# A change to a kernel

A Trainium2 kernel in raw Bass. Each change is traced through the code before it is run; then its result is given, and at the end why.

## The inputs

From the reference program:

~~~python
kernel_name = 'mk_seq_preln_d1_jaxref_r4_557a3c'
_drawn_inputs = setup_inputs
def setup_inputs(seed: int=0):
    np.random.seed(seed)
    _w = jnp.asarray
    def _L0_attn_setup():
        import jax, jax.numpy as jnp
        import numpy as np
        EMBED_DIM = 256
        N_HEADS = 16
        HEAD_DIM = EMBED_DIM // N_HEADS
        MAX_REL = 128
        B, S = (4, 256)
        key = jax.random.key(seed)
        ks = jax.random.split(key, 10)
        sc = 1.0 / np.sqrt(EMBED_DIM)
        return {'q': jax.random.normal(ks[0], (B, S, EMBED_DIM), jnp.float32), 'Wq': jax.random.normal(ks[1], (EMBED_DIM, EMBED_DIM), jnp.float32) * sc, 'bq': jax.random.normal(ks[2], (EMBED_DIM,), jnp.float32) * 0.02, 'Wk': jax.random.normal(ks[3], (EMBED_DIM, EMBED_DIM), jnp.float32) * sc, 'bk': jax.random.normal(ks[4], (EMBED_DIM,), jnp.float32) * 0.02, 'Wv': jax.random.normal(ks[5], (EMBED_DIM, EMBED_DIM), jnp.float32) * sc, 'bv': jax.random.normal(ks[6], (EMBED_DIM,), jnp.float32) * 0.02, 'Wo': jax.random.normal(ks[7], (EMBED_DIM, EMBED_DIM), jnp.float32) * sc, 'bo': jax.random.normal(ks[8], (EMBED_DIM,), jnp.float32) * 0.02, 'rel_table': jax.random.normal(ks[9], (2 * MAX_REL + 1, HEAD_DIM), jnp.float32) * 0.02}
    _L0_attn_in = _L0_attn_setup()
    def _L0_ffn_setup():
        import jax, jax.numpy as jnp
        import numpy as np
        E, H, I = (8, 256, 1024)
        B, S = (4, 512)
        key = jax.random.key(seed)
        k0, k1, k2, k3 = jax.random.split(key, 4)
        s = 0.02
        return {'hidden_states': jax.random.normal(k0, (B, S, H), dtype=jnp.float32), 'w1': jax.random.normal(k1, (E, H, I), dtype=jnp.float32) * s, 'b1': jnp.zeros((E, I), dtype=jnp.float32), 'w2': jax.random.normal(k2, (E, I, H), dtype=jnp.float32) * s, 'b2': jnp.zeros((E, H), dtype=jnp.float32), 'wr': jax.random.normal(k3, (H, E), dtype=jnp.float32) * s, 'br': jnp.zeros((E,), dtype=jnp.float32)}
    _L0_ffn_in = _L0_ffn_setup()
    _d = {'L0_attn_q': _L0_attn_in['q'], 'L0_attn_Wq': _L0_attn_in['Wq'], 'L0_attn_bq': _L0_attn_in['bq'], 'L0_attn_Wk': _L0_attn_in['Wk'], 'L0_attn_bk': _L0_attn_in['bk'], 'L0_attn_Wv': _L0_attn_in['Wv'], 'L0_attn_bv': _L0_attn_in['bv'], 'L0_attn_Wo': _L0_attn_in['Wo'], 'L0_attn_bo': _L0_attn_in['bo'], 'L0_attn_rel_table': _L0_attn_in['rel_table'], 'L0_ffn_w1': _L0_ffn_in['w1'], 'L0_ffn_b1': _L0_ffn_in['b1'], 'L0_ffn_w2': _L0_ffn_in['w2'], 'L0_ffn_b2': _L0_ffn_in['b2'], 'L0_ffn_wr': _L0_ffn_in['wr'], 'L0_ffn_br': _L0_ffn_in['br']}
    _x0 = _d['L0_attn_q']
    _d['L0_attn_q'] = jax.random.normal(jax.random.fold_in(jax.random.key(seed), 1), (2, 2048, 256), dtype=_x0.dtype)
    del _x0
    return _d
def setup_inputs(seed=0):
    import zlib
    import numpy as np
    out = dict(_drawn_inputs(seed))
    spreads = {'L0_ffn_b1': (0.0, 0.409), 'L0_ffn_b2': (0.0, 0.1), 'L0_ffn_br': (0.0, 0.1)}
    factors = {'L0_attn_bq': 24.828, 'L0_attn_bk': 64.0, 'L0_attn_rel_table': 8.0}
    for name, (base, spread) in spreads.items():
        noise = np.random.default_rng([zlib.crc32(name.encode()), seed]).standard_normal(out[name].shape)
        drawn = base * np.exp(spread * noise) if base else spread * noise
        out[name] = jnp.asarray(drawn.astype(out[name].dtype))
    for name, factor in factors.items():
        out[name] = (out[name] * factor).astype(out[name].dtype)
    return out
~~~

## The kernel

This version passes the check below. Parts that the changes do not touch are left out, as marked.

~~~python
import concourse.bass as bass
from concourse import mybir
from contextlib import ExitStack
fp32 = mybir.dt.float32
bf16 = mybir.dt.bfloat16
fp16 = mybir.dt.float16
i32 = mybir.dt.int32
u32 = mybir.dt.uint32
ALU = mybir.AluOpType
ACT = mybir.ActivationFunctionType
AX = mybir.AxisListType
ds = bass.ds
P = 128
B, S, E = 2, 2048, 256
H, D = 16, 16
MAXREL = 128
NREL = 2 * MAXREL + 1
N = B * S
NT = N // P
ST = S // P
BH = B * H
NE, FI = 8, 1024
EPS = 1e-5
Q_PARTS = ("h", "m", "l", "h", "m", "h")
K_PARTS = ("h", "h", "h", "m", "m", "l")
PR = len(Q_PARTS) * D
R_LEFT, R_MAX, R_RIGHT = PR, PR + 3, PR + 5
QR = PR + 8
EXT = S // 4 - 1
VC = 32
EC = 4 * P
NC_ = N // EC
SLOT_TILES = NT + NE - 1
SLOTS = (SLOT_TILES + 1) * P
def sem_wait(eng, sem, value):
    if isinstance(value, int) and value <= 0:
        return
    eng.wait_ge(sem, value)
def wait_apart(eng, sem, value, tick):
    sem_wait(eng, sem, value)
    eng.sem_inc(tick, 1)
def rounds(eng, n, body):
    body(0)
    if n > 1:
        with eng.Fori(1, n) as i:
            body(i)
def project(nc, io, hbm):
    with ExitStack() as ctx:
        sb = lambda n, s, d=fp32: ctx.enter_context(nc.sbuf_tensor(n, s, d))
        sem = lambda n: ctx.enter_context(nc.semaphore(n))
# ... lines 51 to 65 left out
        v = sb("p_v", [P, 2, H, 4, VC])
        relt = sb("p_relt", [D, NREL])
        rele = sb("p_rele", [D, EXT + 1])
        relz = sb("p_relz", [D, P])
# ... lines 70 to 73 left out
        pt = ctx.enter_context(nc.psum_tensor("p_pt", [P, 2, EC], fp32))
        pq = ctx.enter_context(nc.psum_tensor("p_pq", [P, 2, EC], fp32))
        pk = ctx.enter_context(nc.psum_tensor("p_pk", [P, 2, EC], fp32))
        pv = ctx.enter_context(nc.psum_tensor("p_pv", [P, 4, E], fp32))
# ... lines 78 to 91 left out
        STORES = 2 * 6 * 2 + 1
        with nc.Block() as block:
            @block.sync
            def _(sp):
                def load(k, c):
                    sp.dma_start(x[:, k], x_h[:, ds(c, 1)].rearrange("p c t e -> p (c t) e")).then_inc(x_in[k], 16)
# ... lines 98 to 105 left out
                def stores(i):
                    for k in range(2):
                        c = 2 * i + k
                        for n, split, rows in (("q", q_split, Q_PARTS), ("k", k_split, K_PARTS)):
                            for w, need in (("h", 1), ("m", 3), ("l", 4)):
                                sp.wait_ge(split, 4 * c + need)
                                for r, which in enumerate(rows):
                                    if which == w:
# ... lines 114 to 119 left out
                def loads(i):
                    for k in range(2):
                        sp.wait_ge(xn_done, 8 * i + 4 * k + 4)
                        load(k, 2 * i + k + 2)
# ... lines 124 to 132 left out
            def _(pool):
# ... lines 134 to 169 left out
                for r, w in enumerate(K_PARTS):
                    pool.dma_start(hbm["rel"][D * r:D * r + D, :], relp[w][:]).then_inc(rel_stored, 16)
                pool.wait_ge(rel_stored, 16 * len(K_PARTS))
                pool.wait_ge(flags_stored, 16 * (QR - PR + SLOTS // (8 * P)))
            @block.scalar
            def _(act):
                act.wait_ge(weights_in, 96)
                act.activation(bk4[:], bk[:], ACT.Copy, scale=D ** -0.5).then_inc(bk4_done, 1)
                act.wait_ge(bk4_done, 1)
                act.wait_ge(eps_done, 1)
                def chunk(i):
                    for k in range(2):
# ... lines 182 to 184 left out
                        act.wait_ge(turned, c + 1)
                        act.activation(xt[:, k], pt[:], ACT.Copy).then_inc(xt_done, 1)
                        act.wait_ge(q_done, c + 1)
                        sem_wait(act, q_split, i * 8 + 4 * k - 4)
# ... lines 189 to 222 left out
            def _(dve):
                dve.memset(eps[:], EPS).then_inc(eps_done, 1)
                dve.memset(relz[:], 0.0).then_inc(rel_done, 1)
                def norm(k, c):
# ... lines 227 to 236 left out
                    for t in range(4):
                        dve.tensor_scalar(xn[:, k, t], x[:, k, t], mv[:, k, t, 0:1], rs[:, k, t:t + 1],
                                          ALU.subtract, ALU.mult).then_inc(xn_done, 1)
                def split(k, i):
                    c = 2 * i + k
                    f, r = full["q"][:, k], rest["q"]
# ... lines 243 to 259 left out
                edge = MAXREL - 1
                dve.tensor_copy(rele[:, edge:edge + NREL], relt[:]).then_inc(rel_done, 1)
                dve.tensor_scalar(rele[:, 0:edge], relz[:, 0:edge], relt[:, 0:1], None, ALU.add).then_inc(rel_done, 1)
                dve.tensor_scalar(rele[:, edge + NREL:EXT + 1], relz[:, 0:EXT + 1 - edge - NREL],
                                  relt[:, NREL - 1:NREL], None, ALU.add).then_inc(rel_done, 1)
                dve.wait_ge(rel_done, 4)
                dve.tensor_copy(relp["h"][:], rele[:]).then_inc(rel_done, 1)
# ... lines 267 to 274 left out
                def chunk(i):
                    for k in range(2):
                        norm(k, 2 * i + k)
                    for k in range(2):
                        split(k, i)
                rounds(dve, NC_ // 2, chunk)
def scratch(nc):
    def dram(name, shape, dt):
        return nc.dram_tensor(name, shape, dt, kind="Internal").ap()
    return {
        "q": dram("q_stack", [H, QR, N], bf16),
        "k": dram("k_stack", [H, QR, N], bf16),
        "v": dram("v_blocks", [H, P, NT, VC], fp32),
        "rel": dram("rel_stack", [PR, EXT + 1], bf16),
        "x1": dram("x_attended", [N, E], fp32),
        "xn": dram("x_normal", [N, E], fp32),
# ... lines 291 to 293 left out
def far(nc, hbm, ctxn):
    with ExitStack() as ctx:
        sb = lambda n, s, d=fp32: ctx.enter_context(nc.sbuf_tensor(n, s, d))
        sem = lambda n: ctx.enter_context(nc.semaphore(n))
        def row_units(j):
            tiles = [i for i in range(ST) if abs(i - j) > 1]
            n = len(tiles)
            cuts = [round(x * n / 4) for x in range(5)]
            return [tiles[a:b] for a, b in zip(cuts, cuts[1:])]
        def runs(tiles, brk):
            out = []
            for at, i in enumerate(tiles):
                if out and out[-1][0] + out[-1][1] == i and not brk(i):
                    out[-1] = (out[-1][0], out[-1][1] + 1, out[-1][2])
                else:
                    out.append((i, 1, at))
            return out
        ROWT = ST - 2
        NU = 4 * ST
        ident = sb("f_ident", [P, P])
        rel = sb("f_rel", [PR, EXT + 1], bf16)
        q = sb("f_q", [QR, B, S], bf16)
        kl = sb("f_kl", [QR, B, S], bf16)
        kr = sb("f_kr", [QR, B, S], bf16)
        v = sb("f_v", [P, B, ST, VC])
        mq, mk = sb("f_mq", [PR, B, S], bf16), sb("f_mk", [PR, B, S], bf16)
        pb = [sb(f"f_p{i}", [P, ROWT * P]) for i in range(2)]
        os = sb("f_os", [P, 4, P])
        top, top_all, top_rel = sb("f_top", [P, B, 4, ST]), sb("f_top_all", [P, B, ST]), sb("f_top_rel", [P, B, ST])
        terms = sb("f_terms", [P, B, 3, ST])
        GR = 3 * ST
        rest = sb("f_rest", [GR, P])
        part = {w: sb(f"f_t{w}", [GR, B, P], bf16) for w in "hml"}
        sc = [ctx.enter_context(nc.psum_tensor(f"f_sc{i}", [P, 4 * P], fp32)) for i in range(2)]
        m = [ctx.enter_context(nc.psum_tensor(f"f_m{i}", [P, 512], fp32)) for i in range(4)]
        o = ctx.enter_context(nc.psum_tensor("f_o", [P, 4, P], fp32))
        ot = ctx.enter_context(nc.psum_tensor("f_ot", [P, 4, P], fp32))
        ident_done, ones_done, rel_in = sem("f_ident_done"), sem("f_ones_done"), sem("f_rel_in")
        stacks_in, guards_in, m_in, stored = ([sem(f"f_{n}{k}") for k in range(B)] for n in ("in", "guards_in", "m_in", "stored"))
        scored, exps, summed, os_done, turned, ctx_done = (sem(f"f_{n}") for n in ("scored", "exps", "summed", "os_d", "turned", "ctx_d"))
        tick_pe, tick_sp = sem("f_tick_pe"), sem("f_tick_sp")
        to_take, taken, guard_done, guard_turned, split = (
            sem(f"f_{n}") for n in ("to_take", "taken", "guard_d", "guard_turned", "split_d"))
        steps = [st for j in range(ST) for st in [("keys", j, x) for x in range(4)] + [("rel", j, 0)]]
        step_of = {st: i for i, st in enumerate(steps)}
        STEPS = len(steps)
        RING = 4
        reads_before = lambda i: i + sum(kind == "rel" for kind, *_ in steps[:i])
        READS = reads_before(STEPS)
        def heads(body):
            def passes(eng):
                body(None, 0, 0, None)
                body(None, 1, 1, 0)
                for k in range(B):
                    body(k, k, k + 2, k + 1)
                with eng.Fori(1, H - 1) as h:
                    for k in range(B):
                        body(2 * h + k, k, 2 * h + k + 2, 2 * h + k + 1)
                body(BH - 2, 0, None, BH - 1)
                body(BH - 1, 1, None, None)
            return passes
        def rounds_of(pair, k):
            return pair // 2 + 1 if isinstance(pair, int) else (pair - k) // 2 + 1
        with nc.Block() as block:
            @block.sync
            def _(sp):
                flat = lambda ap: ap.rearrange("r h t -> r (h t)")
                at = lambda n, rows, h, k: flat(hbm[n].rearrange("h r t -> r h t")[rows, ds(h, 1), k * S:(k + 1) * S])
                def load_m(h, k):
                    sp.dma_start(mq[:, k], at("q", slice(0, PR), h, k)).then_inc(m_in[k], 16)
                    sp.dma_start(mk[:, k], at("k", slice(0, PR), h, k)).then_inc(m_in[k], 16)
                def load_far(h, k):
                    sp.dma_start(kl[0:PR, k], at("k", slice(0, PR), h, k)).then_inc(stacks_in[k], 16)
                    sp.dma_start(kr[0:PR, k], at("k", slice(0, PR), h, k)).then_inc(stacks_in[k], 16)
                    sp.dma_start(q[0:PR, k], at("q", slice(0, PR), h, k)).then_inc(stacks_in[k], 16)
                    sp.dma_start(v[:, k], hbm["v"].rearrange("h p t c -> p h t c")[:, ds(h, 1), k * ST:(k + 1) * ST]
                                 .rearrange("p h t c -> p (h t) c")).then_inc(stacks_in[k], 16)
                def guards(h, k, pair):
                    wait_apart(sp, split, 4 * pair + 4, tick_sp)
                    for a, row, parts in ((0, R_LEFT, "hml"), (1, R_MAX, "hm"), (2, R_RIGHT, "hml")):
                        for y, w in enumerate(parts):
                            to = hbm["q"][ds(h, 1), row + y, k * S:(k + 1) * S].rearrange("h (t x) -> (h t) x", x=P)
                            sp.dma_start(to, part[w][a * ST:(a + 1) * ST, k]).then_inc(stored[k], 16)
                    wait_apart(sp, stored[k], 16 * GUARD_DMAS * (h + 1), tick_sp)
                    sp.dma_start(q[PR:QR, k], at("q", slice(PR, QR), h, k)).then_inc(guards_in[k], 16)
                GUARD_DMAS = 8
                sp.dma_start(rel[:], hbm["rel"]).then_inc(rel_in, 16)
                load_m(0, 0)
                load_m(0, 1)
                load_far(0, 0)
                sp.wait_ge(to_take, STEPS)
                load_m(1, 0)
                guards(0, 0, 0)
                def during(h, k, m_next=True, far_next=True):
                    n = 2 * h + k
                    nk, nh = 1 - k, h + k
                    if m_next:
                        wait_apart(sp, to_take, STEPS * (n + 2), tick_sp)
                        load_m(nh + 1, nk)
                    if far_next:
                        wait_apart(sp, summed, ST * n, tick_sp)
                        load_far(nh, nk)
                        guards(nh, nk, n + 1)
# ... lines 397 to 407 left out
            def _(pool):
                make_ident(pool, ident, ident_done)
            @block.tensor
            def _(pe):
# ... lines 412 to 414 left out
                def scores(n, k, j, x):
                    u = 4 * j + x
                    sem_wait(pe, exps, NU * n + u - 1)
                    for i, w, place in runs(row_units(j)[x], lambda i: False):
                        side = kl if j < i else kr
                        mm = pe.matmul(sc[u % 2][:, place * P:(place + w) * P], side[:, k, j * P:(j + 1) * P],
                                       q[:, k, i * P:(i + w) * P], start=True, stop=True)
                    mm.then_inc(scored, 1)
                def products(n, k, j):
                    pe.wait_ge(exps, NU * n + 4 * j + 4)
                    if j == 0:
                        sem_wait(pe, os_done, n)
                    for i, w, place in runs([i for i in range(ST) if abs(i - j) > 1], lambda i: i % 4 == 0):
                        g, c = i // 4, i % 4
                        mm = pe.matmul(o[32 * g:32 * g + 32, c:c + w], v[:, k, j], pb[j % 2][:, place * P:(place + w) * P],
                                       start=j == 0, stop=True, skip_group_check=True)
                    mm.then_inc(summed, 1)
                def turn(n):
                    pe.wait_ge(os_done, n + 1)
                    if not isinstance(n, int) or n < BH - 1:
                        sem_wait(pe, split, 4 * (n + 1) + 2)
                    sem_wait(pe, ctx_done, n)
                    for c in range(4):
                        mm = pe.transpose(ot[:, c], os[:, c], ident[:])
                    mm.then_inc(turned, 1)
                def turn_guards(g, k, n):
                    if n is not None:
                        sem_wait(pe, ctx_done, n)
                    wait_apart(pe, guard_done, 2 * g + 2, tick_pe)
                    pe.transpose(ot[0:GR, 0], terms[:, k].rearrange("p a t -> p (a t)"), ident[:])\
                        .then_inc(guard_turned, 1)
                def step(g, k, st):
                    i = step_of[st]
                    kind, t, quarter = st
                    sem_wait(pe, taken, READS * (g - 1) + reads_before(i - RING + 1 + STEPS) if i < RING else READS * g + reads_before(i - RING + 1))
                    if kind == "keys":
                        mm = pe.matmul(m[i % RING][:], mq[:, k, t * P:(t + 1) * P], mk[:, k, quarter * 512:(quarter + 1) * 512], start=True, stop=True)
                    else:
                        mm = pe.matmul(m[i % RING][:, 0:NREL], mq[:, k, t * P:(t + 1) * P],
                                       rel[:, MAXREL - 1:MAXREL - 1 + NREL], start=True, stop=True)
                    mm.then_inc(to_take, 1)
                def body(n, k, g, gs):
                    if n is not None:
                        pe.wait_ge(stacks_in[k], 64 * rounds_of(n, k))
                        pe.wait_ge(guards_in[k], 16 * rounds_of(n, k))
                    if g is not None:
                        pe.wait_ge(m_in[k], 32 * rounds_of(g, k))
                    for j in range(ST):
                        def keys_steps(*quarters):
                            if g is not None:
                                for x in quarters:
                                    step(g, k, ("keys", j, x))
                        if n is not None:
                            scores(n, k, j, 0)
                            if j == 1 and not (isinstance(n, int) and n == 0):
                                turn(n - 1)
                            if j == 4 and gs is not None:
                                turn_guards(gs, 1 - k, n)
                        elif j == 4 and gs is not None:
                            turn_guards(gs, 1 - k, n)
                        keys_steps(0, 1)
                        if n is not None:
                            scores(n, k, j, 1)
                            if j:
                                products(n, k, j - 1)
                            elif not (isinstance(n, int) and n == 0):
                                products(n - 1, 1 - k, ST - 1)
                            scores(n, k, j, 2)
                        keys_steps(2, 3)
                        if n is not None:
                            scores(n, k, j, 3)
                        if g is not None:
                            step(g, k, ("rel", j, 0))
                heads(body)(pe)
                products(BH - 1, 1, ST - 1)
                turn(BH - 1)
            @block.scalar
            def _(act):
                def copy_sums(n):
                    act.wait_ge(summed, ST * n + ST)
                    sem_wait(act, turned, n)
                    act.activation(os[:], o[:], ACT.Copy).then_inc(os_done, 1)
                def body(n, k, g, gs):
                    for j in range(ST):
                        if n is not None:
                            sem_wait(act, summed, ST * n + j - 1)
                        at = 0
                        for x in range(4):
                            if n is not None:
                                u = 4 * j + x
                                w = len(row_units(j)[x]) * P
                                act.wait_ge(scored, NU * n + u + 1)
                                act.activation(pb[j % 2][:, at:at + w], sc[u % 2][:, 0:w], ACT.Exp).then_inc(exps, 1)
                                at += w
                        if j == 0 and n is not None and not (isinstance(n, int) and n == 0):
                            copy_sums(n - 1)
                heads(body)(act)
                copy_sums(BH - 1)
            @block.vector
            def _(dve):
                dve.memset(kl[PR:QR], 0.0).then_inc(ones_done, 1)
                dve.memset(kr[PR:QR], 1.0).then_inc(ones_done, 1)
                dve.wait_ge(ones_done, 2)
                dve.memset(kl[PR:R_RIGHT], 1.0).then_inc(ones_done, 1)
                dve.memset(kr[PR:R_MAX], 0.0).then_inc(ones_done, 1)
                def step(g, k, st):
                    i = step_of[st]
                    kind, t, quarter = st
                    dve.wait_ge(to_take, STEPS * g + i + 1)
                    if kind == "keys":
                        dve.tensor_reduce(top[:, k, quarter, t:t + 1], m[i % RING][:], AX.X, ALU.max).then_inc(taken, 1)
                    else:
                        dve.tensor_reduce(top_rel[:, k, t:t + 1], m[i % RING][:, 0:NREL], AX.X, ALU.max).then_inc(taken, 1)
                        dve.tensor_copy(terms[:, k, 0:3:2, t], m[i % RING][:, 0:NREL:NREL - 1]).then_inc(taken, 1)
                def guard(g, k, stage):
                    if stage == 0:
                        dve.wait_ge(taken, READS * g + READS)
                        dve.tensor_reduce(top_all[:, k], top[:, k].rearrange("p q t -> p t q"), AX.X, ALU.max).then_inc(guard_done, 1)
                    else:
                        dve.wait_ge(guard_done, 2 * g + 1)
                        dve.scalar_tensor_tensor(out=terms[:, k, 1], in0=top_all[:, k], scalar=-1.0, in1=top_rel[:, k],
                                                 op0=ALU.mult, op1=ALU.subtract).then_inc(guard_done, 1)
                def split_guard(g, k, stage):
                    h, mid, low = (part[w][:, k] for w in "hml")
                    if stage == 0:
                        dve.wait_ge(guard_turned, g + 1)
                        sem_wait(dve, stored[k], 128 * (rounds_of(g, k) - 1))
                        dve.tensor_copy(h, ot[0:GR, 0]).then_inc(split, 1)
                        return
                    dve.wait_ge(split, 4 * g + stage)
                    if stage == 1:
                        dve.tensor_tensor(rest[:], ot[0:GR, 0], h, ALU.subtract).then_inc(split, 1)
                    elif stage == 2:
                        dve.tensor_copy(mid, rest[:]).then_inc(split, 1)
                    else:
                        dve.tensor_tensor(low, rest[:], mid, ALU.subtract).then_inc(split, 1)
                def sums(h, k, n):
                    dve.wait_ge(turned, n + 1)
                    c = ctxn[:, ds(h, 1), k].rearrange("p h (g c) x -> p (h g) c x", c=4)
                    dve.tensor_copy(c, ot[:].rearrange("p c (g x) -> p g c x", g=4)[:, :, :, 0:D + 1]).then_inc(ctx_done, 1)
                def body(n, k, g, gs):
                    if g is not None:
                        sem_wait(dve, guard_turned, g - 1)
                    for j in range(ST):
                        if g is not None:
                            for x in range(4):
                                step(g, k, ("keys", j, x))
                                if x == 1 and j == 0 and gs is not None:
                                    guard(gs, 1 - k, 0)
                            step(g, k, ("rel", j, 0))
                        elif j == 0 and gs is not None:
                            guard(gs, 1 - k, 0)
                        if j == 0 and gs is not None:
                            guard(gs, 1 - k, 1)
                        if j == 2 and n is not None and not (isinstance(n, int) and n == 0):
                            prev = (n - 1) // 2 if isinstance(n, int) else ((n - k) // 2 if k else (n - 2) // 2)
                            sums(prev, 1 - k, n - 1)
                        if gs is not None and 5 <= j <= 8:
                            split_guard(gs, 1 - k, j - 5)
                heads(body)(dve)
                sums(H - 1, 1, BH - 1)
                dve.wait_ge(ctx_done, BH)
def near(nc, hbm, ctxn):
    with ExitStack() as ctx:
        sb = lambda n, s, d=fp32: ctx.enter_context(nc.sbuf_tensor(n, s, d))
        sem = lambda n: ctx.enter_context(nc.semaphore(n))
        ident = sb("n_ident", [P, P])
        rel = sb("n_rel", [PR, EXT + 1], bf16)
        kw = [sb(f"n_k{i}", [QR, H, B, 3 * P], bf16) for i in range(2)]
        qw = [sb(f"n_q{i}", [QR, H, B, P], bf16) for i in range(2)]
        vw = [sb(f"n_v{i}", [P, H, B, 3, VC]) for i in range(2)]
        HALF = P // 2
        HB, QB = BH // 2, HALF // 2
        pb = [sb(f"n_p{i}", [P, 2, 2, 2, HB, QB]) for i in range(2)]
        G = BH // 4
        os = sb("n_os", [P, G, P])
        sc = ctx.enter_context(nc.psum_tensor("n_sc", [P, 2, 2, HB, QB], fp32))
        o = ctx.enter_context(nc.psum_tensor("n_o", [P, G, P], fp32))
        ot = ctx.enter_context(nc.psum_tensor("n_ot", [P, G, P], fp32))
# ... lines 594 to 596 left out
        DMAS = 6
        SLOTS_OF = lambda edge: (1, 2) if edge == 0 else (0, 1) if edge == 1 else (0, 1, 2)
        first_step = lambda I: 0 if isinstance(I, int) and I == 0 else 3 * I - 1
        first_pb = lambda buf, edge: 1 if edge is None and buf == 0 else 0
        def tiles(eng, body):
            body(0, 0, 0)
            with eng.Fori(0, ST // 2 - 1) as i:
                for j in range(2):
                    body(2 * i + 1 + j, (1 + j) % 2, None)
            body(ST - 1, 1, 1)
        with nc.Block() as block:
            @block.sync
            def _(sp):
                def load(I, buf, edge):
                    lo = 1 if edge == 0 else 0
                    w = 2 if edge in (0, 1) else 3
                    t0 = I - 1 + lo
                    for b in range(B):
                        sp.dma_start(kw[buf][:, :, b, lo * P:(lo + w) * P],
                                     hbm["k"].rearrange("h r t -> r h t")[:, :, ds(t0 * P + b * S, w * P)]).then_inc(tile_in[buf], 16)
                        sp.dma_start(qw[buf][:, :, b],
                                     hbm["q"].rearrange("h r t -> r h t")[:, :, ds(I * P + b * S, P)]).then_inc(tile_in[buf], 16)
                        sp.dma_start(vw[buf][:, :, b, lo:lo + w],
                                     hbm["v"].rearrange("h p t c -> p h t c")[:, :, ds(t0 + b * ST, w)]).then_inc(tile_in[buf], 16)
                sp.dma_start(rel[:], hbm["rel"]).then_inc(rel_in, 16)
                load(0, 0, 0)
                load(1, 1, None)
                def next_load(I, buf, edge):
                    sp.wait_ge(summed, first_step(I - 1))
                    load(I, buf, edge)
# ... lines 627 to 632 left out
            def _(pool):
                pool.memset(ident[:], 0.0).then_inc(ident_done, 1)
                pool.wait_ge(ident_done, 1)
                pool.affine_select(out=ident[:], in_=ident[:], compare_op=ALU.not_equal, fill=1.0, base=0,
                                   pattern=[[-1, P]], channel_multiplier=1).then_inc(ident_done, 1)
            @block.tensor
            def _(pe):
                pe.wait_ge(ident_done, 2)
                pe.wait_ge(rel_in, 16)
                def scores(buf, s, slot, u):
                    kb, qb = kw[buf], qw[buf]
                    for half in range(2):
# ... lines 645 to 652 left out
                        for i in range(HALF):
                            col = (slot - 1) * P - (s * HALF + i) + 2 * MAXREL - 1
                            mm = pe.matmul(sc[:, half, i // QB, :, i % QB], rel[:, col:col + P],
                                           qb[0:PR, hs, :, s * HALF + i].rearrange("r h b -> r (h b)"),
                                           start=False, stop=True, skip_group_check=True)
                        mm.then_inc(scored, 1)
                def products(I, buf, slot, n, which, step):
                    pe.wait_ge(exps, 4 * step + 4)
                    if n == 0:
                        sem_wait(pe, os_done, I)
                    for g in range(G):
                        for x in range(4):
                            bh = 4 * g + x
                            mm = pe.matmul(o[32 * x:32 * x + 32, g], vw[buf][:, bh // B, bh % B, slot],
                                           pb[which][:, bh // HB, :, :, bh % HB, :].rearrange("p s y q -> p (s y) q"),
                                           start=(n == 0 and g % 4 == 0), stop=True, skip_group_check=True)
                    mm.then_inc(summed, 1)
                def turn(I):
                    sem_wait(pe, os_done, I + 1)
                    sem_wait(pe, ctx_done, I)
                    for g in range(G):
                        mm = pe.transpose(ot[:, g], os[:, g], ident[:])
                    mm.then_inc(turned, 1)
                def tile(I, buf, edge):
                    pe.wait_ge(tile_in[buf], 16 * DMAS if isinstance(I, int) and I < 2 else (I - buf) * (8 * DMAS) + 16 * DMAS)
                    slots, step, p0 = SLOTS_OF(edge), first_step(I), first_pb(buf, edge)
                    for n, slot in enumerate(slots):
                        scores(buf, 0, slot, 2 * (step + n))
                        if n:
                            products(I, buf, slots[n - 1], n - 1, (p0 + n - 1) % 2, step + n - 1)
                        elif edge != 0:
                            products(I - 1, 1 - buf, 2, 2, (p0 + 1) % 2, step - 1)
                        if n == 1 and edge != 0:
                            turn(I - 1)
                        scores(buf, 1, slot, 2 * (step + n) + 1)
# ... lines 688 to 691 left out
            def _(act):
                def tile(I, buf, edge):
                    p0 = first_pb(buf, edge)
                    for n in range(len(SLOTS_OF(edge))):
                        step = first_step(I) + n
                        sem_wait(act, summed, step - 1)
                        for s in range(2):
                            for half in range(2):
                                act.wait_ge(scored, 4 * step + 2 * s + half + 1)
                                act.activation(pb[(p0 + n) % 2][:, half, s], sc[:, half], ACT.Exp).then_inc(exps, 1)
                tiles(act, tile)
            @block.vector
            def _(dve):
                def tile(I, buf, edge):
                    dve.wait_ge(summed, first_step(I) + len(SLOTS_OF(edge)))
                    sem_wait(dve, turned, I)
                    dve.tensor_copy(os[:], o[:]).then_inc(os_done, 1)
                    dve.wait_ge(turned, I + 1)
                    c = ctxn[:, :, :, ds(I, 1), :].rearrange("p h b t c -> p (h b t) c")
                    dve.tensor_tensor(c, ot[:].rearrange("p g (x c) -> p (g x) c", c=VC)[:, :, 0:D + 1], c, ALU.add).then_inc(ctx_done, 1)
                tiles(dve, tile)
                dve.wait_ge(ctx_done, ST)
WS = 64.0
def make_ident(pool, ident, done):
    pool.memset(ident[:], 0.0).then_inc(done, 1)
    pool.wait_ge(done, 1)
    pool.affine_select(out=ident[:], in_=ident[:], compare_op=ALU.not_equal, fill=1.0, base=0,
                       pattern=[[-1, P]], channel_multiplier=1).then_inc(done, 1)
def combine(nc, io, hbm, ctxn, w1, w2, logits):
    with ExitStack() as ctx:
        sb = lambda n, s, d=fp32: ctx.enter_context(nc.sbuf_tensor(n, s, d))
        sem = lambda n: ctx.enter_context(nc.semaphore(n))
# ... lines 724 to 736 left out
        ps = lambda n, s: ctx.enter_context(nc.psum_tensor(n, s, fp32))
# ... lines 738 to 746 left out
        tick_sp = sem("c_tick_sp")
        count = lambda i, b: B * i + b + 1
        def stages(tile, weights=None, load=None):
            def passes(eng):
                def both(e, first=False):
                    if load and not first:
                        load(e)
                    for k in range(2):
                        i = 2 * e + k
                        tile(i, True, not isinstance(i, int) or i >= 1, not isinstance(i, int) or i >= 2)
                        if weights:
                            weights(e, k)
                both(0, True)
                both(1)
                with eng.Fori(2, NE) as e:
                    both(e)
                tile(ST, False, True, True)
                tile(ST + 1, False, False, True)
            return passes
        x_h = io["L0_attn_q"].rearrange("b (t p) e -> p b t e", p=P)
        with nc.Block() as block:
            @block.sync
            def _(sp):
# ... lines 770 to 773 left out
                def load(i):
                    for b in range(B):
                        if not isinstance(i, int):
                            wait_apart(sp, done["xb"], count(i - 1, b), tick_sp)
                        sp.dma_start(x[:, b], x_h[:, b, ds(i, 1)].rearrange("p t e -> p (t e)")).then_inc(x_in[b], 16)
                def stores(i):
                    for b in range(B):
                        sp.wait_ge(done["x1"], count(i, b))
                        sp.dma_start(hbm["x1"].rearrange("(b t p) e -> p b t e", p=P, b=B)[:, b, ds(i, 1)].rearrange("p t e -> p (t e)"),
                                     x1[:, b]).then_inc(stored[b], 16)
                        sp.wait_ge(done["xn"], count(i, b))
                        sp.dma_start(hbm["xn"].rearrange("(b t p) e -> p b t e", p=P, b=B)[:, b, ds(i, 1)].rearrange("p t e -> p (t e)"),
                                     xn[:, b]).then_inc(stored[b], 16)
# ... lines 787 to 794 left out
            def _(pool):
                make_ident(pool, ident, ident_done)
                pool.wait_ge(ident_done, 2)
                pool.wait_ge(consts_in, 64)
                def tile(i):
                    for b in range(B):
                        pool.wait_ge(x_in[b], 16 * i + 16)
                        sem_wait(pool, done["x1"], B * i + b - 1 if not isinstance(i, int) else 0)
                        pool.tensor_tensor(xb[:, b], x[:, b], bo[:], ALU.add).then_inc(done["xb"], 1)
                rounds(pool, ST, tile)
            @block.scalar
            def _(act):
                act.wait_ge(eps_done, 1)
                def load(e, k):
                    act.dma_start(raw[0][:].rearrange("p (c n) -> p c n", c=2) if k == 0 else raw[1][:].rearrange("p (c n) -> p c n", c=8),
                                  io["L0_ffn_w1" if k == 0 else "L0_ffn_w2"][ds(e, 1)].rearrange("a (c p) n -> p (a c) n", p=P))\
                       .then_inc(raw_in[k], 16)
                for k in range(2):
                    load(0, k)
                def tile(i, stage_a, stage_b, stage_c):
                    for b in range(B) if stage_c else ():
                        act.wait_ge(done["xnp"], count(i - 2, b))
                        sem_wait(act, done["lp"], count(i - 3, b))
                        act.activation(xnt[:, b], pn[b][:], ACT.Copy).then_inc(done["xnt"], 1)
                    for b in range(B) if stage_b else ():
                        act.wait_ge(done["mv"], count(i - 1, b))
                        sem_wait(act, done["rs"], count(i - 2, b))
                        act.activation(sd[:, b:b + 1], mv[:, b, 1:2], ACT.Sqrt, bias=eps[:]).then_inc(done["sd"], 1)
                    for b in range(B) if stage_a else ():
                        act.wait_ge(done["ctp"], count(i, b))
                        sem_wait(act, done["o"], count(i - 1, b))
                        act.activation(ct[:, b], pc[b][:], ACT.Copy).then_inc(done["ct"], 1)
                def weights(e, k):
                    act.wait_ge(raw_in[k], 16 * e + 16)
                    w = (w1, w2)[k][0]
                    act.activation(w[:, ds(e, 1)].rearrange("p a n -> p (a n)"), raw[k][:], ACT.Copy, scale=WS).then_inc(hi_done, 1)
                def next_load(e):
                    for k in range(2):
                        act.wait_ge(lo_done, 2 * e - 1 + k)
                        load(e, k)
# ... lines 835 to 903 left out
                def weights(e, k):
                    hi, lo = (w1, w2)[k]
                    dve.wait_ge(hi_done, 2 * e + k + 1)
                    dve.scalar_tensor_tensor(out=lo[:, ds(e, 1)].rearrange("p a n -> p (a n)"), in0=raw[k][:], scalar=WS,
                                             in1=hi[:, ds(e, 1)].rearrange("p a n -> p (a n)"), op0=ALU.mult, op1=ALU.subtract)\
                       .then_inc(lo_done, 1)
# ... lines 910 to 912 left out
def route(nc, io, hbm, logits, gate, slot, owner):
    with ExitStack() as ctx:
        sb = lambda n, s, d=fp32: ctx.enter_context(nc.sbuf_tensor(n, s, d))
        sem = lambda n: ctx.enter_context(nc.semaphore(n))
# ... lines 917 to 929 left out
        pp = ctx.enter_context(nc.psum_tensor("r_pp", [P, NT * NE], fp32))
        pt = ctx.enter_context(nc.psum_tensor("r_pt", [P, NT * NE], fp32))
# ... lines 932 to 935 left out
            def _(sp):
                sp.dma_start(xn[:], hbm["xn"].rearrange("(t p) e -> p t e", p=P)).then_inc(xn_in, 16)
                sp.wait_ge(xn_in, 16)
# ... lines 939 to 956 left out
            def _(act):
                act.wait_ge(gap_done, 1)
                act.activation(ex[:], gap[:], ACT.Exp).then_inc(ex_done, 1)
            @block.tensor
            def _(pe):
                pe.wait_ge(below_done, 1)
                pe.wait_ge(oh_done, 1)
                flat = ohb[:].rearrange("p t e -> p (t e)")
                pe.matmul(pp[:], below[:], flat, start=True, stop=True).then_inc(ranked, 1)
                pe.matmul(pt[:], ones[:], flat, start=True, stop=True).then_inc(ranked, 1)
# ... lines 967 to 969 left out
                def then(ins):
                    n[0] += 1
                    ins.then_inc(step, 1)
                    dve.wait_ge(step, n[0])
# ... lines 974 to 1012 left out
def experts(nc, io, hbm, w1, w2, owner):
    with ExitStack() as ctx:
        sb = lambda n, s, d=fp32: ctx.enter_context(nc.sbuf_tensor(n, s, d))
        sem = lambda n: ctx.enter_context(nc.semaphore(n))
        (w1h, w1l), (w2h, w2l) = w1, w2
        KC, IC = E // P, FI // P
        HC = IC // 2
# ... lines 1020 to 1027 left out
        px = [ctx.enter_context(nc.psum_tensor(f"e_px{k}", [P, KC, P], fp32)) for k in range(2)]
        ph = [ctx.enter_context(nc.psum_tensor(f"e_ph{k}", [P, IC, P], fp32)) for k in range(2)]
        py = [ctx.enter_context(nc.psum_tensor(f"e_py{k}", [P, E], fp32)) for k in range(2)]
# ... lines 1031 to 1038 left out
        def tile_pairs(eng, body):
            body(0, True)
            with eng.Fori(1, T2 - 1) as i:
                body(i, True)
            body(T2 - 1, False)
        with nc.Block() as block:
# ... lines 1045 to 1048 left out
                def load(t, k):
                    sp.dma_start(xs[:, k], xs_h[:, ds(t, 1)].rearrange("p t e -> p (t e)")).then_inc(x_in[k], 16)
                def store(t, k):
                    sp.wait_ge(ys_done, t + 1)
                    sp.dma_start(y_h[:, ds(t, 1)].rearrange("p t e -> p (t e)"), ys[:, k]).then_inc(stored[k], 16)
# ... lines 1054 to 1066 left out
            def _(pool):
                make_ident(pool, ident, ident_done)
# ... lines 1069 to 1074 left out
                def turn(i, k):
                    t = 2 * i + k
                    pe.wait_ge(x_in[k], 16 * i + 16)
                    sem_wait(pe, xl_done, t - 1)
                    for c in range(KC):
                        mm = pe.transpose(px[k][:, c], xs[:, k, c * P:(c + 1) * P], ident[:])
                    mm.then_inc(xt_done, 1)
                def up(i, k, e):
                    t = 2 * i + k
                    pe.wait_ge(xl_done, t + 1)
                    sem_wait(pe, g_done, IC * (t - 1))
                    for n in range(IC):
                        terms = [(w, x, c) for w, x in ((w1h, xh), (w1h, xl), (w1l, xh)) for c in range(KC)]
                        for m, (w, x, c) in enumerate(terms):
                            mm = pe.matmul(ph[k][:, n], w[:, ds(e, 1), c * FI + n * P:c * FI + (n + 1) * P].rearrange("p a n -> p (a n)"),
                                           x[:, k, c], start=m == 0, stop=m == len(terms) - 1)
                        if n % HC == HC - 1:
                            mm.then_inc(h_done, 1)
                def down(i, k, e):
                    t = 2 * i + k
                    pe.wait_ge(gl_done, t + 1)
                    sem_wait(pe, ys_done, t - 1)
                    terms = [(x, w, n) for n in range(IC) for x, w in ((gh, w2h), (gl, w2h), (gh, w2l))]
                    for m, (x, w, n) in enumerate(terms):
                        mm = pe.matmul(py[k][:], x[:, k, n], w[:, ds(e, 1), n * E:(n + 1) * E].rearrange("p a n -> p (a n)"),
                                       start=m == 0, stop=m == len(terms) - 1)
                    mm.then_inc(y_done, 1)
                def tiles(i, more):
                    e = [pe.value_load(owner[0:1, ds(2 * i + k, 1)], min_val=0, max_val=NE - 1) for k in range(2)]
                    for k in range(2):
                        up(i, k, e[k])
                    for k in range(2) if more else ():
                        turn(i + 1, k)
                    for k in range(2):
                        down(i, k, e[k])
# ... lines 1110 to 1113 left out
            def _(act):
                act.wait_ge(b1_turned, 1)
                act.activation(b1[:], px[0][:, 0, 0:NE * IC], ACT.Copy).then_inc(b1_done, 1)
                act.wait_ge(b1_done, 1)
                def high(i, k):
                    t = 2 * i + k
                    act.wait_ge(xt_done, t + 1)
                    sem_wait(act, h_done, 2 * (t - 1))
                    act.activation(xh[:, k], px[k][:], ACT.Copy).then_inc(xh_done, 1)
                def tiles(i, more):
                    e = [act.value_load(owner[0:1, ds(2 * i + k, 1)], min_val=0, max_val=NE - 1) for k in range(2)]
                    for k in range(2):
                        t = 2 * i + k
                        sem_wait(act, gl_done, t - 1)
                        for n in range(IC):
                            if n % HC == 0:
                                act.wait_ge(h_done, 2 * t + n // HC + 1)
                            act.activation(g[:, k, n], ph[k][:, n], ACT.Gelu, bias=b1[:, ds(e[k] * IC + n, 1)], scale=1.0 / WS)\
                               .then_inc(g_done, 1)
                    for k in range(2) if more else ():
                        high(i + 1, k)
# ... lines 1135 to 1139 left out
                def low(i, k):
                    dve.wait_ge(xh_done, 2 * i + k + 1)
                    dve.tensor_tensor(xl[:, k], px[k][:], xh[:, k], ALU.subtract).then_inc(xl_done, 1)
# ... lines 1143 to 1164 left out
def gather(nc, hbm, out, gate, slot):
    with ExitStack() as ctx:
        sb = lambda n, s, d=fp32: ctx.enter_context(nc.sbuf_tensor(n, s, d))
        sem = lambda n: ctx.enter_context(nc.semaphore(n))
        CH = 8
# ... lines 1170 to 1175 left out
            def _(pool):
                for t in range(NT):
                    pool.indirect_dma_start(out=y[:, t], out_offset=None, in_=hbm["y"],
                                            in_offset=bass.IndirectOffsetOnAxis(ap=slot[:, t:t + 1], axis=0),
                                            bounds_check=SLOTS - 1, oob_is_err=True).then_inc(y_in[t // CH], 16)
            @block.vector
            def _(dve):
                dve.wait_ge(x_in, 16)
                for t in range(NT):
                    dve.wait_ge(y_in[t // CH], 16 * CH)
                    dve.scalar_tensor_tensor(out=x1[:, t], in0=y[:, t], scalar=gate[:, t:t + 1], in1=x1[:, t], op0=ALU.mult, op1=ALU.add)\
                       .then_inc(done, 1)
            @block.sync
            def _(sp):
                sp.dma_start(x1[:], hbm["x1"].rearrange("(t p) e -> p t e", p=P)).then_inc(x_in, 16)
                for c in range(NT // CH):
                    sp.wait_ge(done, CH * (c + 1))
                    sp.dma_start(out_h[:, c * CH:(c + 1) * CH], x1[:, c * CH:(c + 1) * CH]).then_inc(stored, 16)
                sp.wait_ge(stored, 16 * (NT // CH))
def build(nc, io, out):
    hbm = scratch(nc)
    project(nc, io, hbm)
    with ExitStack() as ctx:
        sb = lambda n, s, d=fp32: ctx.enter_context(nc.sbuf_tensor(n, s, d))
        logits = sb("logits", [P, B, ST, NE])
        gate, slot, owner = sb("gate", [P, NT]), sb("slot", [P, NT], u32), sb("owner", [P, SLOT_TILES + 1], i32)
        with ExitStack() as attention:
            ctxn = attention.enter_context(nc.sbuf_tensor("ctxn", [P, H, B, ST, D + 1], fp32, side="right"))
# ... lines 1204 to 1211 left out
def kernel(**inputs):
# ... lines 1213 to 1217 left out
    for name, value in inputs.items():
        a = np.ascontiguousarray(value)
        arrays[f"in_{name}"] = a
        io[name] = nc.dram_tensor(f"in_{name}", a.shape, mybir.dt.from_np(a.dtype), kind="ExternalInput").ap()
    out = nc.dram_tensor("out", (B, S, E), fp32, kind="ExternalOutput").ap()
# ... lines 1223 to 1226 left out
~~~

## The check

Each version is built for the chip and then run in the instruction-level simulator with its race detector on. The run must end, and the outputs must be finite and agree with the reference within bounds. A version can fail by a data race, a semaphore race, a deadlock, NaN or inf, wrong values, a read of memory that it has not written, or a refusal by the build. The simulator fills memory that was never written with NaN and refuses most reads of bytes that still belong to an earlier tile.

## Change 1, to the kernel above

~~~diff
--- before.py
+++ after.py
@@ -332,14 +332,13 @@
         stacks_in, guards_in, m_in, stored = ([sem(f"f_{n}{k}") for k in range(B)] for n in ("in", "guards_in", "m_in", "stored"))
         scored, exps, summed, os_done, turned, ctx_done = (sem(f"f_{n}") for n in ("scored", "exps", "summed", "os_d", "turned", "ctx_d"))
         tick_pe, tick_sp = sem("f_tick_pe"), sem("f_tick_sp")
-        to_take, taken, guard_done, guard_turned, split = (
-            sem(f"f_{n}") for n in ("to_take", "taken", "guard_d", "guard_turned", "split_d"))
+        to_take, taken, ends_done, guard_done, guard_turned, split = (
+            sem(f"f_{n}") for n in ("to_take", "taken", "ends_d", "guard_d", "guard_turned", "split_d"))
         steps = [st for j in range(ST) for st in [("keys", j, x) for x in range(4)] + [("rel", j, 0)]]
         step_of = {st: i for i, st in enumerate(steps)}
         STEPS = len(steps)
         RING = 4
-        reads_before = lambda i: i + sum(kind == "rel" for kind, *_ in steps[:i])
-        READS = reads_before(STEPS)
+        rels_before = lambda i: sum(kind == "rel" for kind, *_ in steps[:i])
         def heads(body):
             def passes(eng):
                 body(None, 0, 0, None)
@@ -440,13 +439,16 @@
                 def turn_guards(g, k, n):
                     if n is not None:
                         sem_wait(pe, ctx_done, n)
+                    pe.wait_ge(ends_done, ST * g + ST)
                     wait_apart(pe, guard_done, 2 * g + 2, tick_pe)
                     pe.transpose(ot[0:GR, 0], terms[:, k].rearrange("p a t -> p (a t)"), ident[:])\
                         .then_inc(guard_turned, 1)
                 def step(g, k, st):
                     i = step_of[st]
                     kind, t, quarter = st
-                    sem_wait(pe, taken, READS * (g - 1) + reads_before(i - RING + 1 + STEPS) if i < RING else READS * g + reads_before(i - RING + 1))
+                    sem_wait(pe, taken, STEPS * g + i - RING + 1)
+                    if steps[i - RING][0] == "rel":
+                        sem_wait(pe, ends_done, ST * g if i < RING else ST * g + rels_before(i - RING + 1))
                     if kind == "keys":
                         mm = pe.matmul(m[i % RING][:], mq[:, k, t * P:(t + 1) * P], mk[:, k, quarter * 512:(quarter + 1) * 512], start=True, stop=True)
                     else:
@@ -495,6 +497,8 @@
                     sem_wait(act, turned, n)
                     act.activation(os[:], o[:], ACT.Copy).then_inc(os_done, 1)
                 def body(n, k, g, gs):
+                    if g is not None:
+                        sem_wait(act, guard_turned, g - 1)
                     for j in range(ST):
                         if n is not None:
                             sem_wait(act, summed, ST * n + j - 1)
@@ -506,6 +510,10 @@
                                 act.wait_ge(scored, NU * n + u + 1)
                                 act.activation(pb[j % 2][:, at:at + w], sc[u % 2][:, 0:w], ACT.Exp).then_inc(exps, 1)
                                 at += w
+                        if g is not None:
+                            act.wait_ge(to_take, STEPS * g + step_of["rel", j, 0] + 1)
+                            act.activation(terms[:, k, 0:3:2, j], m[step_of["rel", j, 0] % RING][:, 0:NREL:NREL - 1], ACT.Copy)\
+                               .then_inc(ends_done, 1)
                         if j == 0 and n is not None and not (isinstance(n, int) and n == 0):
                             copy_sums(n - 1)
                 heads(body)(act)
@@ -525,10 +533,9 @@
                         dve.tensor_reduce(top[:, k, quarter, t:t + 1], m[i % RING][:], AX.X, ALU.max).then_inc(taken, 1)
                     else:
                         dve.tensor_reduce(top_rel[:, k, t:t + 1], m[i % RING][:, 0:NREL], AX.X, ALU.max).then_inc(taken, 1)
-                        dve.tensor_copy(terms[:, k, 0:3:2, t], m[i % RING][:, 0:NREL:NREL - 1]).then_inc(taken, 1)
                 def guard(g, k, stage):
                     if stage == 0:
-                        dve.wait_ge(taken, READS * g + READS)
+                        dve.wait_ge(taken, STEPS * g + STEPS)
                         dve.tensor_reduce(top_all[:, k], top[:, k].rearrange("p q t -> p t q"), AX.X, ALU.max).then_inc(guard_done, 1)
                     else:
                         dve.wait_ge(guard_done, 2 * g + 1)
~~~

### Trace

1. The diff, hunk by hunk, all in `far`.
- Hunk 1: adds semaphore `ends_done`; drops `reads_before` and `READS`; adds `rels_before`.
- Hunk 2: TensorE `turn_guards` gains `pe.wait_ge(ends_done, ST * g + ST)`. TensorE `step` waits on `taken` at `STEPS * g + i - RING + 1`, and on `ends_done` when step `i - RING` is a rel step. It touches the ring `m[0..3]`.
- Hunk 3: ScalarE `body` gains `sem_wait(act, guard_turned, g - 1)`.
- Hunk 4: ScalarE waits on `to_take`, copies columns 0 and 256 of `m[step_of["rel", j, 0] % RING]` into `terms[:, k, 0:3:2, j]`, and increments `ends_done`.
- Hunk 5: the VectorE `tensor_copy` into `terms` and its `taken` increment go; `guard` stage 0 waits at `STEPS * g + STEPS`.

2. Constants. ST = 16, five steps per row, STEPS = 80, RING = 4, BH = 32. The rel step of row j has i = 5j + 4, slot (5j + 4) % 4 = j % 4. Each `m[i]` is [128, 512] fp32, 2048 bytes per partition, the size of one bank. Since 80 % 4 = 0, slots carry over from one g to the next unchanged.

3. Do the `taken` counts hold? VectorE now increments once per step, 80 per g. TensorE step (g, i) overwrites the slot of global step 80g + i - 4 and needs 80g + i - 3 reads, which is the new expression. For g = 0, i = 0..3 the values are -3..0 and `sem_wait` skips them; i = 4 waits for 1; g = 1, i = 0 waits for 77, the read of step 76 in slot 0; g = 31, i = 79 waits for 2556 of 2560. Inside the `Fori` g is at least 4, so the value is positive. `guard` stage 0 waits for 80g + 80, all reduces of that g, including the one that writes the last `top_rel` column. The counts agree.

4. Does TensorE overwrite a rel slot before ScalarE has read it? For i < 4, `steps[i - RING]` indexes steps 76..79, and only i = 3 meets the rel step 79. The wait is 16g: skipped at g = 0, 16 at g = 1, all copies of g = 0. For i = 8, step 4 is rel and `rels_before(5)` = 1, giving 16g + 1. For i = 78, step 74 is rel of row 14 and `rels_before(75)` = 15, giving 16g + 15. ScalarE increments once per row in row order, so each value names the right copy. The overwrite is guarded.

5. Who reads the rel slot, and what orders the readers? The writer is `pe.matmul(m[i % RING][:, 0:NREL], ...)` with `then_inc(to_take, 1)`. There are now two readers on two engines.
- VectorE: `dve.wait_ge(to_take, STEPS * g + i + 1)`, then `tensor_reduce(top_rel[...], m[i % RING][:, 0:NREL], ...)`.
- ScalarE: `act.wait_ge(to_take, STEPS * g + step_of["rel", j, 0] + 1)`, then the `activation` on `[:, 0:NREL:NREL - 1]` of the same tensor.
For g = 0, j = 0 both wait for `to_take` >= 5 and both read `m[0]` on all 128 partitions.

6. Is there any indirect order between them? In the first pass, `body(None, 0, 0, None)`, n is None, so ScalarE skips the `summed` and `scored` waits, and `guard_turned` at -1 is skipped. Its first wait is `to_take` >= 5. That value needs `taken` >= 1 only, the reduce of step 0, not the reduce of step 4. ScalarE never waits on `taken`, and VectorE never waits on `ends_done`. The paths through TensorE come too late: step 8 waits for `taken` >= 5 and `ends_done` >= 1, after both reads. The same holds in a middle trip (g = 10, j = 7: both wait for 840, slot 3) and the last (g = 31, j = 15: both wait for 2560, slot 3). Before the change the reduce and the copy both sat on VectorE, so one engine alone read the bank. The Trainium skill, "PSUM — Partial Sum Buffer", states that any two different engines on one bank and quadrant collide, a ScalarE read with a VectorE read included, whether or not the columns are the same, and that the colliding readers mostly get wrong data. It advises guarding by bank, not by address. No semaphore separates these two reads, on any of the 512 rel steps: an unordered PSUM bank conflict.

7. Writes to `terms`. ScalarE writes rows 0 and 2 of `terms[:, k]`, VectorE writes row 1 in `guard` stage 1; the bytes are disjoint. The transpose in `turn_guards(g)` reads all three rows after `ends_done` >= 16g + 16 and `guard_done` >= 2g + 2, so all 48 columns are written first. ScalarE rewrites `terms[:, k]` at g after `guard_turned` >= g - 1, which is the transpose of g - 2, the earlier user of the same k: g = 2 waits for 1. Both directions are covered.

8. Operand legality. A strided fp32 PSUM read of two columns and an fp32 SBUF write with step 32 elements on ScalarE; the access table of the same skill page lets ScalarE read PSUM, and both addresses are multiples of 4 bytes. `Copy` and `Exp` alternate; the Trainium skill, "ScalarE: Activation LUTs", says copy is in every table set, so no load is forced. One more semaphore keeps `far` near thirty of the 256 on the core, of which some are reserved. Nothing here for the build to refuse.

9. Can the new waits form a cycle? TensorE order in row j: scores 0, keys 0 and 1, scores 1, products j - 1, scores 2, keys 2 and 3, scores 3, rel. ScalarE order: four exps of row j, the ends copy of row j, and at j = 0 `copy_sums(n - 1)`.
- Keys quarter 3 of row j + 1 (i = 5j + 8) waits for the ends copy of row j. That copy needs the exps of row j, whose scores are issued earlier on TensorE, and rel step j, issued earlier there too.
- `scores(n, k, j + 1, 1)` needs the exp of unit 4j + 3, and later ones need exps of row j + 1, which follow the ends copy of row j; rel step j is already issued by then.
- `turn(n - 1)` at j = 1 needs `os_done` >= n from `copy_sums(n - 1)`, which now follows the ends copy of row 0; rel step 0 precedes j = 1 on TensorE.
- `turn_guards(gs)` at j = 4 needs the ends copies of the previous pass, which precede this pass's exps on ScalarE.
- ScalarE at the head of pass g needs the transpose of g - 2, issued at j = 4 of the previous pass.
Every wait points backwards, so no cycle appears.

10. Unseen parts. Lines 397 to 407 of the sync queue are left out; the printed sync waits use `to_take`, `summed`, `split` and `stored`, whose counts are unchanged. If `READS` appeared in the omitted lines the build would fail, which the printed lines neither show nor exclude.

11. Weighing. Counts, `terms` ordering, legality and liveness close in steps 3, 4, 7, 8 and 9. The fault that remains is that of steps 5 and 6: ScalarE and VectorE read one bank of `m` released by the same `to_take` value, with nothing between them, first at g = 0, j = 0 on `m[0]`. The missing order is present on every schedule and arises in the first pass of `far`, ahead of any wrong value it could cause. The remaining doubt is whether the detector counts two reads as a conflict; the bank rule does. The forecast is a PSUM bank conflict reported as a data race.

Verdict before the run: it fails with a data race (chance of passing: 14 in 100).

### Result

The version failed with a data race.

~~~text
PsumBankConflict: PSUM bank conflict (core 0): Activation READ(f_m0) and the earlier DVE READ(f_m0) both use PSUM bank 2, partitions 0-31, and nothing orders them: the earlier instruction is DVE instruction #186 and engine Activation is only synchronized with DVE instructions through #182.
Prior Instruction I-5944 : DVE TensorReduce wait:S[f_to_take]>=5 out=[dt.float32@f_top_rel_set:[[32, 128], [1, 1]]] in=[dt.float32@f_m0_set:[[512, 128], [1, 257]]] op=AluOpType.max axis=AxisListType.X  update:S[f_taken]++1
Current Instruction I-4439 : ACT Activation wait:S[f_to_take]>=5 out=[dt.float32@f_terms_set:[[96, 128], [32, 2]]] in=[dt.float32@f_m0_set:[[512, 128], [256, 2]], 0, 1, 0] func=ActivationFunctionType.Copy  update:S[f_ends_d]++1
~~~

## Trying a fix

Steps 5 and 6 found this fault: the ACT copy and the DVE reduce (instruction #186) both wait for `to_take` >= 5 and read `f_m0`, PSUM bank 2, unordered. ScalarE must instead wait on `taken`, whose count for the rel reduce already implies the matmul finished.

~~~diff
--- before.py
+++ after.py
@@ -512,5 +512,5 @@
                                 at += w
                         if g is not None:
-                            act.wait_ge(to_take, STEPS * g + step_of["rel", j, 0] + 1)
+                            act.wait_ge(taken, STEPS * g + step_of["rel", j, 0] + 1)
                             act.activation(terms[:, k, 0:3:2, j], m[step_of["rel", j, 0] % RING][:, 0:NREL:NREL - 1], ACT.Copy)\
                                .then_inc(ends_done, 1)
~~~

`taken` at 80g + 5j + 5 is the rel reduce of row j, itself after its matmul, so write, reduce and copy are ordered; TensorE reuses the slot after `ends_done`. VectorE reaches that reduce using only TensorE and ScalarE work from earlier rows, `sums` at row 2 included, so no cycle appears. Later `taken` increments follow the counted ones on VectorE. The left-out lines and a hidden conflict over `terms` are the remaining risk. Chance of passing: 90 in 100.

The patched version passed the check.

The run confirms the order for the simulator; the patched version was not run on a chip. The patch cures the fault and gives up the overlap of the two reads, which the bank rule forbids. "VectorE reaches that reduce using only TensorE and ScalarE work from earlier rows" is false: it needs the rel matmul of the same row and, where n is set, that row's first exps. They precede the copy, so no cycle follows.

## Why change 1 failed

The deciding rule is in the Trainium skill, "PSUM — Partial Sum Buffer": two engines on one bank and quadrant at once raise a collision, read against read included. In the original kernel both reads were VectorE instructions, so only one engine read the bank. On a chip, overlapping reads would end with status 1004 and mostly wrong data (not run).

The trace in hindsight. Steps 5 and 6 decided it. Recounts hold: 77 and 2556 in step 3, 16g + 15 in step 4, 840 and 2560 in step 6, 512 rel steps. The result settles the doubt of step 11, since two reads count as a conflict. It also settles step 10, which rested on left-out sync lines: the build went through, so no leftover `READS` stopped it. The patched version keeps every other wait and passes, consistent with steps 3, 4, 7 and 9. Step 8's "near thirty" semaphores was an estimate; the printed names give 25.

To carry over. When a PSUM access moves to another engine, list every read and write of that bank and quadrant by the other engines and check that semaphores order each of them against it, directly or through other engines; two readers that only wait on the producer's semaphore are left free to collide.
